# Token embedding, gated scan mixer and top-1 routed expert feed-forward

A Trainium2 kernel in raw Bass, and a series of changes to it. Each change is traced through the code, then its result is given.

The kernel embeds 4096 tokens in G = 8 groups of 512, runs a gated complex scan mixer on each group, routes every token to one of 8 experts and applies that expert's feed-forward layer. In the first phase the Pool, tensor and vector queues each walk a loop with index i, in which several groups are in flight at different stages. Counting semaphores such as `x2_made`, `pos_made` and `d_factors` carry one increment per group and order the engines, while two-slot buffers such as `row` and `H` are indexed by `g % 2`. Rows are scattered by expert into `sorted_rows` in DRAM. A plan of SLOTS = 40 tiles then drives a second phase, in which `pipeline` overlaps the feed-forward stages and Pool's `put` scatters the results to the output.

## The inputs

The reference program's inputs, by name, type and shape:

~~~text
x: int32 [16, 256]
L0_tok_W: float32 [128, 50257]
L0_tok_b: float32 [128]
L0_attn_omega: float32 [128]
L0_attn_log_gamma: float32 [128]
L0_attn_dt: float32 []
L0_attn_W_psi: float32 [256, 128]
L0_attn_b_psi: float32 [256]
L0_attn_W_phi: float32 [256, 128]
L0_attn_b_phi: float32 [256]
L0_attn_W_bs: float32 [128, 128]
L0_attn_b_bs: float32 [128]
L0_attn_W_btx: float32 [128, 128]
L0_attn_b_btx: float32 [128]
L0_attn_W_bth: float32 [128, 256]
L0_attn_b_bth: float32 [128]
L0_attn_w_gate: float32 [1, 128]
L0_attn_b_gate: float32 [1]
L0_attn_tau: float32 [1]
L0_attn_beta: float32 [1]
L0_attn_mimo_w: float32 [16, 8, 8]
L0_attn_band_idx: int32 [4, 32]
L0_ffn_Ws: float32 [128, 8]
L0_ffn_bs: float32 [8]
L0_ffn_W1: float32 [8, 128, 512]
L0_ffn_b1: float32 [8, 512]
L0_ffn_W2: float32 [8, 512, 128]
L0_ffn_b2: float32 [8, 128]
~~~

## The kernel

This version passes the check below. Parts that the changes do not touch are left out, as marked.

~~~python
from contextlib import ExitStack
import numpy as np
import concourse.bass as bass
from concourse import mybir
ALU = mybir.AluOpType
ACT = mybir.ActivationFunctionType
AX = mybir.AxisListType
F32 = mybir.dt.float32
I32 = mybir.dt.int32
P = 128
BATCH, SEQ, D = 16, 256, 128
T = BATCH * SEQ
TILES = T // P
GT = 4
GN = GT * P
GB = GN // SEQ
G = T // GN
BANDS = 4
BW = D // BANDS
E = 8
F = 512
FC = F // P
REGION = T + P
DUMMY = E * REGION
SLOTS = TILES + E
RC = D + 4
LN_EPS = 1e-5
NORM_EPS2 = 1e-24
TWO_PI = 2.0 * np.pi
PI_A = 6.28125
PI_B = float(np.float32(TWO_PI - PI_A))
PI_C = float(TWO_PI - PI_A - PI_B)
ROUND = 12582912.0
W_PSI, W_PHI, W_BS, W_BTX, W_BTH, W_GATE, W_MIMO, W_PHIN = 0, 2, 4, 5, 6, 8, 9, 10
NW = 12
(C_BPSI, C_BPHI, C_BBS, C_BBTX, C_BBTH, C_OMEGA, C_LGAM, C_DT, C_BGATE, C_TAU, C_BETA) = (0, 2, 4, 5, 6, 7, 8, 9, 10, 11, 12)
NC = 13
K_ADT, K_NR, K_R, K_NBG, K_BT, K_TINV, K_BETA, K_RL, K_T = range(9)
def lm_tower(nc, ids, emb, emb_b, wcat, vecs, band, gate_ws, gate_bs, w1, b1, w2, b2, out):
    sorted_rows = nc.dram_tensor("sorted_rows", [DUMMY + P, RC], F32, kind="Internal").ap()
    out_rows = out.rearrange("b l d -> (b l) d")
    with ExitStack() as ctx:
        def sb(name, shape, dt=F32):
            return ctx.enter_context(nc.sbuf_tensor(name, shape, dt))
        def sem(name):
            return ctx.enter_context(nc.semaphore(name))
        bank = [ctx.enter_context(nc.psum_tensor(f"bank{i}", [P, 512], F32)) for i in range(8)]
        idx = sb("idx", [P, TILES], I32)
        embb = sb("embb", [P, D])
        W = sb("W", [P, NW, P])
# ... lines 51 to 102 left out
        H = sb("H", [P, 2, 2, GN])
        hsq = sb("hsq", [P, 2, GN])
        xp = sb("xp", [P, 4, GN])
        NSTAT = 10
# ... lines 107 to 127 left out
        mp = sb("mp", [P, 8, E])
        mcmp = sb("mcmp", [P, E, TILES])
        mcmp2 = sb("mcmp2", [P, SLOTS, E])
        mt = sb("mt", [P, 8, SLOTS])
        iota_s = sb("iota_s", [P, SLOTS])
        plan = sb("plan", [P, 2 * SLOTS + E], I32)
        hb, hg, hT = rot[:, 0:2, :], rot[:, 2:4, :], u[:, :, :]
        y2, y2T, yb, yo = (g_s[:, r, c:c + 2 * P].rearrange("p (a b) -> p a b", b=P)
# ... lines 136 to 138 left out
        names = (
# ... lines 140 to 145 left out
            "h2_stats d_factors x2_made x2_turned x2T_made router_logits shifted8 exps8 onehot_made "
            "ranks_made pos_made scattered0 scattered1 "
            "plan_made padded rows_in0 rows_in1 rows_in2 rows_in3 rows_in4 rows_in5 rows_in6 rows_in7 "
            "y2_made y2_turned y2T_made hidden hidden_b hidden_g hidden_turned hT_made y_sum y_made "
            "put0 put1 put_ticks y_steps rows_ready "
            "pool_steps act_steps dve_steps f_act_steps").split()
        S = {n: sem(n) for n in names}
        class Steps:
            def __init__(self, eng, name):
                self.eng, self.sem, self.n = eng, S[name], 0
            def go(self, ins):
                self.n += 1
                ins.then_inc(self.sem, 1)
            def wait(self):
                self.eng.wait_ge(self.sem, self.n)
            def __call__(self, ins):
                self.go(ins)
                self.wait()
        def bc(ap, axis, shape):
            return ap.unsqueeze(axis).broadcast_to(shape)
        def rsqrt(step, eng, y, v, t):
            step(eng.tensor_scalar(y.bitcast(I32), v.bitcast(I32), -0.5, 1597463007.0, ALU.mult, ALU.add))
            for _ in range(3):
                step(eng.tensor_tensor(t, y, y, ALU.mult))
                step(eng.tensor_tensor(t, t, v, ALU.mult))
                step(eng.tensor_scalar(t, t, -0.5, 1.5, ALU.mult, ALU.add))
                step(eng.tensor_tensor(y, y, t, ALU.mult))
        def tiles(buf, g):
            return buf[:, g * GT:(g + 1) * GT]
        def at(buf, i):
            if isinstance(i, int):
                return buf[:, i, :]
            return buf[:, bass.ds(i, 1), :].rearrange("p a b -> p (a b)")
        def expert(eng, t):
            return eng.value_load(plan[0:1, t:t + 1] if isinstance(t, int) else plan[0:1, bass.ds(t, 1)],
                                  min_val=0, max_val=E - 1)
        def pipeline(eng, stages):
            first, last = 4, SLOTS - 2
            def slot(t, k, whole):
                for lead, stage in stages:
                    if whole or 0 <= t + k + lead < SLOTS:
                        stage(t + k + lead, (k + lead) % 2)
            for t in range(-2, first, 2):
                for k in range(2):
                    slot(t, k, False)
            with eng.Fori(first, last - 1, 2) as t:
                for k in range(2):
                    slot(t, k, True)
            for t in range(last, SLOTS + 4, 2):
                for k in range(2):
                    slot(t, k, False)
        b4 = lambda ap: ap.rearrange("p (b t) -> p b t", b=GB)
        block = ctx.enter_context(nc.Block())
        @block.sync
        def _(sp):
            sp.dma_start(idx[:, :], ids).then_inc(S["idx_in"], 16)
# ... lines 202 to 214 left out
            for e in range(E):
                r = sp.value_load(plan[0:1, 2 * SLOTS + e:2 * SLOTS + e + 1], min_val=0, max_val=DUMMY - P)
                sp.dma_start(sorted_rows[bass.ds(r, P), :], padrow[:, :]).then_inc(S["padded"], 16)
            sp.wait_ge(S["padded"], 16 * (E + 1))
            for k in range(2):
                sp.wait_ge(S[f"scattered{k}"], 16 * GT * (G // 2))
            def load(t, k):
                r = sp.value_load(plan[0:1, bass.ds(SLOTS + t, 1)], min_val=0, max_val=DUMMY)
                sp.dma_start(at(xr, t), sorted_rows[bass.ds(r, P), :]).then_inc(S[f"rows_in{k}"], 16)
            for k in range(8):
                load(k, k)
            with sp.Fori(8, SLOTS - 7, 8) as t:
                for k in range(8):
                    sp.wait_ge(S[f"rows_in{k}"], 2 * t)
                    sp.sem_inc(S["rows_ready"], 1)
                    load(t + k, k)
            for k in range(8):
                sp.wait_ge(S[f"rows_in{k}"], 2 * SLOTS)
                sp.sem_inc(S["rows_ready"], 1)
            for k in range(2):
                sp.wait_ge(S[f"put{k}"], 16 * SLOTS // 2)
        @block.gpsimd
        def _(pool):
# ... lines 238 to 240 left out
            def gather(g):
                for t in range(g * GT, (g + 1) * GT):
                    pool.indirect_dma_start(
                        out=feat[:, t, :], out_offset=None, in_=emb,
                        in_offset=bass.IndirectOffsetOnAxis(ap=idx[:, t:t + 1], axis=0),
                    ).then_inc(S[f"gathered{g % 2}"], 16)
            gather(0)
            step(pool.memset(padrow[:, :], 0.0))
            pool.memset(padrow[:, D + 3:D + 4], float(T)).then_inc(S["pads_made"], 1)
            kw = dict(allow_small_or_imprecise_dtypes=True)
            step(pool.memset(ones[:, :], 1.0))
            step(pool.memset(ident[:, :], 0.0))
            step(pool.memset(upper[:, :], 1.0))
            step(pool.affine_select(out=ident[:, :], in_=ident[:, :], compare_op=ALU.not_equal, fill=1.0,
                                    base=0, pattern=[[-1, P]], channel_multiplier=1))
            step(pool.affine_select(out=upper[:, :], in_=upper[:, :], compare_op=ALU.is_gt, fill=0.0,
                                    base=0, pattern=[[1, P]], channel_multiplier=-1))
            step(pool.iota(iota_p[:, :], pattern=[[0, 1]], base=0, channel_multiplier=1, **kw))
            step(pool.iota(iota_t[:, :], pattern=[[1, SEQ]], base=0, channel_multiplier=0, **kw))
            step(pool.iota(iota_s[:, :], pattern=[[1, SLOTS]], base=0, channel_multiplier=0, **kw))
            step(pool.iota(tokid[:, :], pattern=[[P, TILES]], base=0, channel_multiplier=1, **kw))
            step(pool.iota(expb[:, :], pattern=[[REGION, E]], base=0, channel_multiplier=0, **kw))
            step(pool.iota(eights[:, :], pattern=[[-1, E]], base=E, channel_multiplier=0, **kw))
# ... lines 264 to 271 left out
            def z_factors(g):
                p = g % 2
                pool.wait_ge(S["z_stats"], g + 1)
                if g >= 2:
                    pool.wait_ge(S["xn_made"], g - 1)
                mean, var = mvz[:, p, :, 0], mvz[:, p, :, 1]
                a, v, y, t = (zs[:, k, :, :] for k in range(4))
                step(tt(a[:, 0, :], mean, mean, ALU.mult))
                step(tt(a[:, 0, :], a[:, 0, :], var, ALU.add))
                step(ts(v[:, 0, :], a[:, 0, :], float(D), NORM_EPS2, ALU.mult, ALU.max))
                step(ts(v[:, 1, :], v[:, 0, :], LN_EPS, 0.0, ALU.mult, ALU.add))
                step(tt(v[:, 1, :], v[:, 1, :], var, ALU.add))
                rsqrt(step, pool, y, v, t)
                step(tt(a[:, 1, :], mean, y[:, 1, :], ALU.mult))
                step(ts(zout[:, p, 2, :], a[:, 1, :], -1.0, 0.0, ALU.mult, ALU.add))
                pool.tensor_copy(zout[:, p, 0:2, :], y).then_inc(S["z_factors"], 1)
            full = [P, GT, 2, BANDS]
            B = lambda k: bt_[:, k, :, :, :]
# ... lines 290 to 293 left out
            def bands_a(g):
                pool.wait_ge(S["stats_copied"], g + 1)
                if g == 0:
                    pool.wait_ge(S["setup_made"], 1)
                s1, s2, x12, x34, q = (st[:, :, 2 * k:2 * k + 2, 0:BANDS] for k in range(5))
                v, t2 = v2(1), v2(3)
                step(ts(m, st[:, :, 0:2, BANDS], 1.0 / D, 0.0, ALU.mult, ALU.add))
                step(ts(v, st[:, :, 2:4, BANDS], 1.0 / D, 0.0, ALU.mult, ALU.add))
                step(tt(t2, m, m, ALU.mult))
                step(tt(v, v, t2, ALU.subtract))
                step(ts(v, v, 0.0, None, ALU.max))
                step(ts(v, v, 36.0 * LN_EPS, None, ALU.add))
                rsqrt(step, pool, r, v, t2)
                Q = B(5)
                step(tt(Q, q, bc(bq[:, :, :], 1, full), ALU.add))
                ta, tb = B(6), B(7)
                step(tt(ta, Q, mB, ALU.mult))
                step(tt(ta, x12, ta, ALU.subtract))
                step(tt(ta, ta, rB, ALU.mult))
                step(tt(tb[:, :, 0, :], Q[:, :, 1, :], mB[:, :, 0, :], ALU.mult))
                step(tt(tb[:, :, 1, :], Q[:, :, 0, :], mB[:, :, 1, :], ALU.mult))
                step(tt(tb, x34, tb, ALU.subtract))
                step(tt(tb, tb, rB, ALU.mult))
                step(tt(al[:, :, 0, :], ta[:, :, 0, :], ta[:, :, 1, :], ALU.add))
                step(tt(al[:, :, 1, :], tb[:, :, 0, :], tb[:, :, 1, :], ALU.subtract))
                d, nm = B(9), B(10)
                step(ts(nm, mB, float(BW), 0.0, ALU.mult, ALU.add))
                step(ts(d, s1, 2.0, 0.0, ALU.mult, ALU.add))
                step(tt(d, d, nm, ALU.subtract))
                step(tt(d, d, mB, ALU.mult))
                step(tt(d, s2, d, ALU.subtract))
                step(tt(d, d, rB, ALU.mult))
                step(tt(d, d, rB, ALU.mult))
                step(tt(dens, d[:, :, 0, :], d[:, :, 1, :], ALU.add))
                sq, a2, ab, t4, vm, mx = B(12), v4(13), v4(14), v4(15), v4(16), v4(17)
                step(tt(sq, al, al, ALU.mult))
                step(tt(a2, sq[:, :, 0, :], sq[:, :, 1, :], ALU.add))
                step(ts(vm, a2, 1e-30, None, ALU.max))
                rsqrt(step, pool, ab, vm, t4)
                step(tt(ab, ab, a2, ALU.mult))
                step(ts(ab, ab, kv[:, K_TINV:K_TINV + 1], None, ALU.mult))
                for o, a, b in ((mx[:, :, 0:2], ab[:, :, 0:2], ab[:, :, 2:4]),
                                (mx[:, :, 2:3], mx[:, :, 0:1], mx[:, :, 1:2])):
                    step(tt(o, a, b, ALU.subtract))
                    step(ts(o, o, 0.0, None, ALU.max))
                    step(tt(o, o, b, ALU.add))
                tt(e4[:, 0, :, :], ab, mx[:, :, 2:3].broadcast_to([P, GT, BANDS]), ALU.subtract)\
                    .then_inc(S["logits4"], 1)
            def bands_b(g):
                pool.wait_ge(S["exps4"], g + 1)
                ex4, sm, ck, fn, mf, yt = e4[:, 1, :, :], v4(18), v4(13), B(12), B(10), v4(19)
                step(tt(sm[:, :, 0:2], ex4[:, :, 0:2], ex4[:, :, 2:4], ALU.add))
                step(tt(sm[:, :, 2:3], sm[:, :, 0:1], sm[:, :, 1:2], ALU.add))
                y_, t_ = yt[:, :, 0:1], yt[:, :, 1:2]
                rsqrt(step, pool, y_, sm[:, :, 2:3], t_)
                step(tt(t_, y_, y_, ALU.mult))
                step(tt(ck, ex4, t_.broadcast_to([P, GT, BANDS]), ALU.mult))
                step(ts(ck, ck, float(BANDS) / BW, None, ALU.mult))
                step(tt(fn, al, bc(ck, 2, full), ALU.mult))
                step(ts(dens, dens, kv[:, K_BETA:K_BETA + 1], None, ALU.mult))
                step(tt(fn[:, :, 0, :], fn[:, :, 0, :], dens, ALU.add))
                step(tt(fn, fn, rB, ALU.mult))
                step(tt(mf, fn, mB, ALU.mult))
                if g >= 1:
                    pool.wait_ge(S["t12_turned"], g)
                step(ts(t12[:, :, 0:BANDS], fn[:, :, 0, :], 1.0, 0.0, ALU.mult, ALU.add))
                step(ts(t12[:, :, BANDS:2 * BANDS], fn[:, :, 1, :], -1.0, 0.0, ALU.mult, ALU.add))
                tt(t12[:, :, 2 * BANDS:], mf[:, :, 1, :], mf[:, :, 0, :], ALU.subtract).then_inc(S["t12_made"], 1)
            def d_factors(g):
                p = g % 2
                pool.wait_ge(S["h2_stats"], g + 1)
                mean, var = mvd[:, :, 0], mvd[:, :, 1]
                v, y, t = (ds_[:, k, :] for k in range(3))
                step(ts(v, var, LN_EPS, None, ALU.add))
                rsqrt(step, pool, y, v, t)
                step(tt(t, mean, y, ALU.mult))
                step(pool.tensor_copy(row[:, p, :, D:D + 1], y.unsqueeze(2)))
                step(ts(row[:, p, :, D + 1:D + 2], t.unsqueeze(2), -1.0, 0.0, ALU.mult, ALU.add))
                pool.tensor_copy(row[:, p, :, D + 3:D + 4], tiles(tokid, g).unsqueeze(2)).then_inc(S["d_factors"], 1)
            def scatter(g):
                p = g % 2
                pool.wait_ge(S["pos_made"], g + 1)
                for j in range(GT):
                    pool.indirect_dma_start(
                        out=sorted_rows, out_offset=bass.IndirectOffsetOnAxis(ap=posi[:, p, j:j + 1], axis=0),
                        in_=row[:, p, j, :], in_offset=None,
                    ).then_inc(S[f"scattered{p}"], 16)
            z_factors(0)
            z_factors(1)
            for i in range(G + 4):
                if i + 2 < G:
                    pool.wait_ge(S[f"gathered{i % 2}"], 16 * GT * (i // 2 + 1))
                    gather(i + 2)
                if 0 <= i - 2 < G:
                    bands_a(i - 2)
                    bands_b(i - 2)
                if 0 <= i - 2 < G:
                    d_factors(i - 2)
                if i + 2 < G:
                    z_factors(i + 2)
                if 0 <= i - 3 < G:
                    scatter(i - 3)
            def put(t, k):
                pool.wait_ge(S["put_ticks"], t)
                pool.wait_ge(S["y_made"], t + 1)
                tt(tick[:, :], ones[:, 0:1], ones[:, 0:1], ALU.mult).then_inc(S["put_ticks"], 1)
                pool.indirect_dma_start(
                    out=out_rows, out_offset=bass.IndirectOffsetOnAxis(ap=yid[:, k, :], axis=0),
                    in_=yo[:, k, :], in_offset=None, bounds_check=T - 1, oob_is_err=False,
                ).then_inc(S[f"put{k}"], 16)
            with pool.Fori(0, SLOTS - 1, 2) as t:
                for k in range(2):
                    put(t + k, k)
        @block.scalar
        def _(act):
            A = act.activation
            step = Steps(act, "act_steps")
            act.wait_ge(S["setup_in"], 80)
            A(kv[:, K_T:K_T + 1], vec[:, C_LGAM:C_LGAM + 1], ACT.Exp).then_inc(S["lgam_exp"], 1)
            act.wait_ge(S["decay_log"], 1)
            A(kv[:, K_R:K_R + 1], kv[:, K_RL:K_RL + 1], ACT.Exp).then_inc(S["tables_made"], 1)
            act.wait_ge(S["angles_made"], 1)
            A(tab[:, 0:2, :], ang[:, :, :], ACT.Sin).then_inc(S["tables_made"], 1)
            A(tab[:, 2, :], ang[:, 0, :], ACT.Sin).then_inc(S["tables_made"], 1)
            def xT_copy(g):
                act.wait_ge(S["xn_turned"], g + 1)
                if g >= 2:
                    act.wait_ge(S["stats_sum"], g - 1)
                A(xT[:, g % 2, :], bank[6][:, :], ACT.Copy).then_inc(S["xT_made"], 1)
# ... lines 423 to 479 left out
            def gelu(t, k):
                act.wait_ge(S["hidden_b"], t + 1)
                if not (isinstance(t, int) and t < 2):
                    act.wait_ge(S["hidden_turned"], t - 1)
                A(hg[:, k, :], hb[:, k, :], ACT.Gelu).then_inc(S["hidden_g"], 1)
            def hT_copy(t, k):
                act.wait_ge(S["hidden_turned"], t + 1)
                if not (isinstance(t, int) and t < 2):
                    act.wait_ge(S["y_sum"], t - 1)
                A(hT[:, k, :], bank[4 + k][:, :], ACT.Copy).then_inc(S["hT_made"], 1)
            pipeline(act, ((0, gelu), (-2, hT_copy)))
        @block.tensor
        def _(pe):
# ... lines 493 to 503 left out
            def turn(dst, src, done):
                for j in range(GT):
                    last = pe.transpose(dst[:, j * P:(j + 1) * P], src[:, j, :], ident[:, :])
                last.then_inc(S[done], 1)
            def z_turn(g):
                pe.wait_ge(S["xn_made"], g + 1)
                if g >= 2:
                    pe.wait_ge(S["bth_read"], g - 1)
                turn(bank[6], xn, "xn_turned")
            z_turn(0)
            pe.wait_ge(S["setup_made"], 1)
            for i in range(G + 4):
# ... lines 516 to 532 left out
                        last = mm(bank[r][:, :], W[:, W_PSI + r, :], x, start=True, stop=True)
                    last.then_inc(S["psi_proj"], 1)
                    if i >= 3:
                        pe.wait_ge(S["h2_stats"], i - 2)
                    mm(bank[2][:, :], W[:, W_GATE, :], x, start=True, stop=True).then_inc(S["gate_proj"], 1)
                    if i >= 3:
                        pe.wait_ge(S["x2T_made"], i - 2)
                    mm(bank[3][:, :], W[:, W_BS, :], x, start=True, stop=True).then_inc(S["bs_proj"], 1)
                if 0 <= i - 1 < G:
                    g = i - 1
                    if g >= 1:
                        pe.wait_ge(S["prod_made"], g)
                    for r in range(2):
                        last = mm(bank[4 + r][:, :], W[:, W_PHI + r, :], xT[:, g % 2, :], start=True, stop=True)
                    last.then_inc(S["phi_proj"], 1)
                if 0 <= i - 2 < G:
                    g = i - 2
                    pe.wait_ge(S["t12_made"], g + 1)
                    if g >= 2:
                        pe.wait_ge(S["pos_made"], g - 1)
                    for j in range(GT):
                        last = pe.transpose(bank[7][0:3 * BANDS, j * P:(j + 1) * P], t12[:, j, :], ident[:, :])
                    last.then_inc(S["t12_turned"], 1)
                    pe.wait_ge(S["t12_copied"], g + 1)
                    if i < G:
                        pe.wait_ge(S["psi_read"], i + 1)
                    for r in range(2):
                        last = mm(bank[r][:, :], selT[:, r, :], t12T[:, :], start=True, stop=True)
                    last.then_inc(S["spread"], 1)
                    pe.wait_ge(S["uu_made"], g + 1)
                    if i < G:
                        pe.wait_ge(S["gate_exp"], i + 1)
                    for j in range(GT):
                        c = slice(j * P, (j + 1) * P)
                        for r in range(2):
                            mm(bank[2][:, c], uu[:, r, c], W[:, W_MIMO, :], start=(r == 0), stop=False)
                        last = mm(bank[2][:, c], t12T[:, c], mimoC[:, :], start=False, stop=True)
                    last.then_inc(S["mixed"], 1)
# ... lines 571 to 580 left out
                        for k, s in enumerate(srcs):
                            o = (j * NSTAT + k) * (BANDS + 1)
                            rhs = sel5[:, :] if k < 8 else wq[:, k - 8, :]
                            last = mm(bank[7][:, o:o + BANDS + 1], s, rhs, start=True, stop=True)
                    last.then_inc(S["stats_sum"], 1)
                if 0 <= i - 2 < G:
                    g = i - 2
                    pe.wait_ge(S["x2_made"], g + 1)
                    if i < G:
                        pe.wait_ge(S["bs_read"], i + 1)
                    turn(bank[3], x2, "x2_turned")
                if i + 1 < G:
                    z_turn(i + 1)
                if 0 <= i - 3 < G:
                    g = i - 3
                    pe.wait_ge(S["x2T_made"], g + 1)
                    if g + 2 < G:
                        pe.wait_ge(S["stats_copied"], g + 3)
                    if g >= 1:
                        pe.wait_ge(S["pos_made"], g)
                    for j in range(GT):
                        last = mm(bank[7][:, j * E:(j + 1) * E], x2T[:, g % 2, j * P:(j + 1) * P], gws[:, :],
                                  start=True, stop=True)
                    last.then_inc(S["router_logits"], 1)
                    pe.wait_ge(S["onehot_made"], g + 1)
                    for j in range(GT + 1):
                        o = bank[7][:, j * E:(j + 1) * E]
                        for s in range(j):
                            last = mm(o, ones[:, :], oh[:, s, :], start=(s == 0), stop=(s == j - 1 and j == GT))
                        if j < GT:
                            last = mm(o, upper[:, :], oh[:, j, :], start=(j == 0), stop=True)
                    last.then_inc(S["ranks_made"], 1)
            pe.wait_ge(S["weights_in"], 64)
            pe.wait_ge(S["plan_made"], 1)
            def x_turn(t, k):
                pe.wait_ge(S["y2_made"], t + 1)
                if not (isinstance(t, int) and t < 2):
                    pe.wait_ge(S["y2T_made"], t - 1)
                pe.transpose(bank[k][:, 0:P], y2[:, k, :], ident[:, :]).then_inc(S["y2_turned"], 1)
            def up(t, k):
                pe.wait_ge(S["y2T_made"], t + 1)
                if not (isinstance(t, int) and t < 2):
                    pe.wait_ge(S["hidden_b"], t - 1)
                e = expert(pe, t)
                mm(bank[2 + k][:, :], y2T[:, k, :], at(w1s, e), start=True, stop=True).then_inc(S["hidden"], 1)
            def h_turn(t, k):
                pe.wait_ge(S["hidden_g"], t + 1)
                if not (isinstance(t, int) and t < 2):
                    pe.wait_ge(S["hT_made"], t - 1)
                for c in range(FC):
                    last = pe.transpose(bank[4 + k][:, c * P:(c + 1) * P], hg[:, k, c * P:(c + 1) * P], ident[:, :])
                last.then_inc(S["hidden_turned"], 1)
            def down(t, k):
                pe.wait_ge(S["hT_made"], t + 1)
                if not (isinstance(t, int) and t < 2):
                    pe.wait_ge(S["y_made"], t - 1)
                e = expert(pe, t)
# ... lines 638 to 643 left out
        def _(dve):
# ... lines 645 to 649 left out
            dve.wait_ge(S["consts_made"], 1)
            step(ts(kc(K_ADT), col(C_DT), -1.0, None, ALU.mult))
            step.go(tt(kc(K_ADT), kc(K_ADT), col(C_DT), ALU.max))
            step.go(ts(kc(K_NBG), col(C_BGATE), -1.0, None, ALU.mult))
            step.go(tt(kc(K_BT), col(C_BBTX), col(C_BBTH), ALU.add))
            step.go(ts(kc(K_BETA), col(C_BETA), 1.0 / BW, None, ALU.mult))
            step.go(ts(kc(K_TINV), col(C_TAU), 1e-4, None, ALU.max))
            step.wait()
            step(dve.reciprocal(kc(K_TINV), kc(K_TINV)))
            step.go(ts(kc(K_TINV), kc(K_TINV), 1.0 / BW, None, ALU.mult))
            dve.wait_ge(S["lgam_exp"], 1)
            step(tt(kc(K_RL), kc(K_T), kc(K_ADT), ALU.mult))
            ts(kc(K_RL), kc(K_RL), -1.0, None, ALU.mult).then_inc(S["decay_log"], 1)
            step(ts(ang[:, 1, :], iota_t[:, :], kc(K_ADT), col(C_OMEGA), ALU.mult, ALU.mult))
            step.go(cp(ang[:, 0, :], ang[:, 1, :]))
            step.go(ts(rnd[:, 0, :], ang[:, 1, :], 1.0 / TWO_PI, 0.25, ALU.mult, ALU.add))
            step.go(ts(rnd[:, 1, :], ang[:, 1, :], 1.0 / TWO_PI, None, ALU.mult))
            step.wait()
            step(ts(rnd[:, :, :], rnd[:, :, :], ROUND, None, ALU.add))
            step(ts(rnd[:, :, :], rnd[:, :, :], -ROUND, None, ALU.add))
            for part in (PI_A, PI_B, PI_C):
                step(stt(ang[:, :, :], rnd[:, :, :], -part, ang[:, :, :], ALU.mult, ALU.add))
            step(ts(ang[:, 0, :], ang[:, 0, :], np.pi / 2, None, ALU.add))
            ts(ang[:, :, :], ang[:, :, :], 3.1415925, -3.1415925, ALU.min, ALU.max).then_inc(S["angles_made"], 1)
            step(cp(bandf[:, :], bandi[:, :]))
            step(ts(bandf[:, :], bandf[:, :], iota_p[:, 0:1], None, ALU.is_equal))
            step(dve.tensor_reduce(sel5[:, 0:BANDS], bandf[:, :].rearrange("p (k w) -> p k w", k=BANDS), AX.X, ALU.add))
            for r in range(2):
                step.go(ts(bphib[:, r, :], ones[:, :], col(C_BPHI + r), None, ALU.mult))
            for s in range(3):
                step.go(cp(selz[:, s, s * BANDS:(s + 1) * BANDS], sel5[:, 0:BANDS]))
# ... lines 681 to 691 left out
            def z_stats(g):
                p = g % 2
                dve.wait_ge(S[f"gathered{p}"], 16 * GT * (g // 2 + 1))
                f = tiles(feat, g)
                step(tt(f, f, bc(embb[:, :], 1, [P, GT, D]), ALU.add))
                if g >= 2:
                    dve.wait_ge(S["z_factors"], g - 1)
                for j in range(GT):
                    step.go(dve.bn_stats(bnz[:, p, j, :], f[:, j, :]))
                step.wait()
                for j in range(GT):
                    last = dve.bn_aggr(mvz[:, p, j, :], bnz[:, p, j, :])
                    if j < GT - 1:
                        step.go(last)
                last.then_inc(S["z_stats"], 1)
            def z_rows(g):
                p = g % 2
                dve.wait_ge(S["z_factors"], g + 1)
                if g >= 1:
                    dve.wait_ge(S["xn_turned"], g)
                f = tiles(feat, g)
                for j in range(GT):
                    last = ts(xn[:, j, :], f[:, j, :], zout[:, p, 1, j:j + 1], zout[:, p, 2, j:j + 1],
                              ALU.mult, ALU.add)
                    step.go(last)
                step.wait()
                for j in range(GT):
                    last = ts(f[:, j, :], f[:, j, :], zout[:, p, 0, j:j + 1], None, ALU.mult)
                    if j < GT - 1:
                        step.go(last)
                last.then_inc(S["xn_made"], 1)
            cs = lambda k: bc(tab[:, k, :], 1, [P, GB, SEQ])
            def cs2(k):
                return bc(tab[:, k:k + 2, :], 2, [P, 2, GB, SEQ])
            def psi_turn(g):
                p = g % 2
                dve.wait_ge(S["psi_proj"], g + 1)
                for k, (r, c) in enumerate(((0, 0), (1, 1), (1, 0), (0, 1))):
                    last = stt(b4(rot[:, k, :]), b4(bank[r][:, :]), col(C_BPSI + r), cs(c), ALU.add, ALU.mult)
                    if k < 3:
                        step.go(last)
                last.then_inc(S["psi_read"], 1)
                dve.wait_ge(S["psi_read"], g + 1)
                step.wait()
                step.go(tt(psi[:, p, 0, :], rot[:, 0, :], rot[:, 1, :], ALU.add))
                step(tt(psi[:, p, 1, :], rot[:, 2, :], rot[:, 3, :], ALU.subtract))
            def scan(g, k, made, w_made, dst, t0, turned=None):
                p = g % 2
                dve.wait_ge(S[made], g + 1)
# ... lines 741 to 744 left out
                dve.wait_ge(S[w_made], g + 1)
                step(tt(u[:, :, :], psi[:, p, :, :], bc(wg[:, :], 1, [P, 2, GN]), ALU.mult))
                step(dve.tensor_tensor_scan(g_s[:, :, :].rearrange("p a b -> p (a b)"),
                                            decay[:, :, :].rearrange("p a b -> p (a b)"),
# ... lines 749 to 752 left out
                step.wait()
                if k == 0 and g >= 1:
                    dve.wait_ge(S["bth_proj"], g)
                for r in range(2):
# ... lines 757 to 761 left out
            def scout(g):
                scan(g, 0, "sp1_made", "w1_made", hprev, 1).then_inc(S["hprev_made"], 1)
            def main_scan(g):
                scan(g, 1, "sp2_made", "w2_made", hpad, 2)
                step.wait()
                tap = lambda k: hpad[:, :, 2 - k:2 - k + SEQ]
                f4 = fir[:, :, :].rearrange("p r (b t) -> p (r b) t", b=GB)
                h4 = H[:, g % 2, :, :].rearrange("p r (b t) -> p (r b) t", b=GB)
                step(stt(f4, tap(1), 4.0, tap(0), ALU.mult, ALU.add))
                if g >= 2:
                    dve.wait_ge(S["stats_sum"], g - 1)
                tt(h4, f4, tap(2), ALU.add).then_inc(S["H_made"], 1)
            def products(g):
                dve.wait_ge(S["H_made"], g + 1)
                dve.wait_ge(S["phi_proj"], g + 1)
                if g >= 1:
                    dve.wait_ge(S["stats_sum"], g)
                for k, (hr, pr) in enumerate(((0, 0), (1, 1), (0, 1), (1, 0))):
                    last = stt(xp[:, k, :], bank[4 + pr][:, :], col(C_BPHI + pr), H[:, g % 2, hr, :], ALU.add, ALU.mult)
                    if k < 3:
                        step.go(last)
                last.then_inc(S["prod_made"], 1)
            def weigh(g):
                dve.wait_ge(S["spread"], g + 1)
                if g >= 1:
                    dve.wait_ge(S["mixed"], g)
                step.go(tt(uu[:, 0, :], H[:, g % 2, 0, :], bank[0][:, :], ALU.mult))
                tt(uu[:, 1, :], H[:, g % 2, 1, :], bank[1][:, :], ALU.mult).then_inc(S["uu_made"], 1)
            def residual(g):
                p = g % 2
                dve.wait_ge(S["mixed"], g + 1)
                if g >= 2:
                    dve.wait_ge(S[f"scattered{p}"], 16 * GT * (g // 2))
                h2 = row[:, p, :, 0:D]
                step(tt(h2, tiles(feat, g), bank[2][:, :].rearrange("p (a b) -> p a b", a=GT), ALU.add))
                for j in range(GT):
                    step.go(dve.bn_stats(bnd[:, j, :], h2[:, j, :]))
                step.wait()
                if g >= 1:
                    dve.wait_ge(S["d_factors"], g)
                for j in range(GT):
                    last = dve.bn_aggr(mvd[:, j, :], bnd[:, j, :])
                    if j < GT - 1:
                        step.go(last)
                last.then_inc(S["h2_stats"], 1)
            def x2_rows(g):
                p = g % 2
                dve.wait_ge(S["d_factors"], g + 1)
                if g >= 1:
                    dve.wait_ge(S["x2_turned"], g)
                for j in range(GT):
                    last = ts(x2[:, j, :], row[:, p, j, 0:D], row[:, p, j, D:D + 1], row[:, p, j, D + 1:D + 2],
                              ALU.mult, ALU.add)
                    if j < GT - 1:
                        step.go(last)
                last.then_inc(S["x2_made"], 1)
            def route(g):
                p = g % 2
                dve.wait_ge(S["router_logits"], g + 1)
                e3 = [P, GT, E]
                first, pick, best = lt[:, 1, :, :], lt[:, 2, :, :], lt[:, 3, :, :]
                step(tt(lg[:, :, :], bank[7][:, 0:GT * E].rearrange("p (a b) -> p a b", a=GT),
                        bc(gbs[:, :], 1, e3), ALU.add))
                step(dve.tensor_reduce(lm[:, 0, :], lg[:, :, :], AX.X, ALU.max))
                tt(lt[:, 0, :, :], lg[:, :, :], bc(lm[:, 0, :], 2, e3), ALU.subtract).then_inc(S["shifted8"], 1)
                step(tt(pick, lg[:, :, :], bc(lm[:, 0, :], 2, e3), ALU.is_ge))
                step(tt(first, pick, bc(eights[:, :], 1, e3), ALU.mult))
                step(dve.tensor_reduce(lm[:, 1, :], first, AX.X, ALU.max))
                tt(oh[:, :, :], first, bc(lm[:, 1, :], 2, e3), ALU.is_equal).then_inc(S["onehot_made"], 1)
                dve.wait_ge(S["exps8"], g + 1)
                step(dve.tensor_reduce(lm[:, 2, :], ex[:, :, :], AX.X, ALU.add))
                step(dve.reciprocal(row[:, p, :, D + 2:D + 3], lm[:, 2, :].unsqueeze(2)))
                a, b = pos[:, 0, :, :], pos[:, 1, :, :]
                step(tt(base[:, 1, :], base[:, 0, :], expb[:, :], ALU.add))
                dve.wait_ge(S["ranks_made"], g + 1)
                dve.wait_ge(S["onehot_made"], g + 1)
                step.go(tt(a, bank[7][:, 0:GT * E].rearrange("p (a b) -> p a b", a=GT), bc(base[:, 1, :], 1, e3), ALU.add))
                step.wait()
                step.go(tt(base[:, 0, :], base[:, 0, :], bank[7][:, GT * E:(GT + 1) * E], ALU.add))
                step(tt(b, a, oh[:, :, :], ALU.mult))
                step(dve.tensor_reduce(lm[:, 3, :], b, AX.X, ALU.add))
                cp(posi[:, p, :], lm[:, 3, :]).then_inc(S["pos_made"], 1)
            z_stats(0)
            z_stats(1)
            z_rows(0)
            for i in range(G + 4):
                if 0 <= i < G:
                    psi_turn(i)
                if 0 <= i - 1 < G:
                    main_scan(i - 1)
                if 0 <= i - 2 < G:
                    weigh(i - 2)
                if 0 <= i - 1 < G:
                    products(i - 1)
                if 0 <= i - 2 < G:
                    residual(i - 2)
                if 0 <= i < G:
                    scout(i)
                if 0 <= i - 2 < G:
                    x2_rows(i - 2)
                if i + 1 < G:
                    z_rows(i + 1)
                if i + 2 < G:
                    z_stats(i + 2)
                if 0 <= i - 3 < G:
                    route(i - 3)
            n_e = base[:, 0, :]
            begun, ends, starts = (mp[:, k, :] for k in range(3))
            full = [P, E, TILES]
            step.go(cp(mcmp[:, :, :], bc(n_e, 2, full)))
            step.go(ts(mp[:, 4, :], expb[:, :], 0.0, 1.0, ALU.mult, ALU.add))
            step.wait()
            step(ts(mt[:, 7, 0:TILES], iota_s[:, 0:TILES], float(P), None, ALU.mult))
            step(tt(mcmp[:, :, :], mcmp[:, :, :], bc(mt[:, 7, 0:TILES], 1, full), ALU.is_gt))
            step(dve.tensor_reduce(begun, mcmp[:, :, :], AX.X, ALU.add))
            step(dve.tensor_tensor_scan(ends, mp[:, 4, :], begun, 0.0, ALU.mult, ALU.add))
            step(tt(starts, ends, begun, ALU.subtract))
            fs = [P, SLOTS, E]
            step(tt(mcmp2[:, :, :], bc(iota_s[:, :], 2, fs), bc(starts, 1, fs), ALU.is_ge))
            step(dve.tensor_reduce(mt[:, 0, :], mcmp2[:, :, :], AX.X, ALU.add))
            step(ts(mt[:, 0, :], mt[:, 0, :], -1.0, None, ALU.add))
            step(tt(mcmp2[:, :, :], mcmp2[:, :, :], bc(starts, 1, fs), ALU.mult))
            step(dve.tensor_reduce(mt[:, 1, :], mcmp2[:, :, :], AX.X, ALU.max))
            step(tt(mt[:, 2, :], iota_s[:, :], mt[:, 1, :], ALU.subtract))
            step(ts(mt[:, 2, :], mt[:, 2, :], float(P), None, ALU.mult))
            step(stt(mt[:, 3, :], mt[:, 0, :], float(REGION), mt[:, 2, :], ALU.mult, ALU.add))
            step(ts(mt[:, 4, :], iota_s[:, :], ends[:, E - 1:E], None, ALU.is_ge))
            step(ts(mt[:, 5, :], mt[:, 3, :], -1.0, float(DUMMY), ALU.mult, ALU.add))
            step(tt(mt[:, 5, :], mt[:, 5, :], mt[:, 4, :], ALU.mult))
            step(tt(mt[:, 3, :], mt[:, 3, :], mt[:, 5, :], ALU.add))
            step(tt(mp[:, 5, :], n_e, expb[:, :], ALU.add))
            step.go(cp(plan[:, 0:SLOTS], mt[:, 0, :]))
            step.go(cp(plan[:, SLOTS:2 * SLOTS], mt[:, 3, :]))
            step.wait()
            cp(plan[:, 2 * SLOTS:], mp[:, 5, :]).then_inc(S["plan_made"], 1)
            dve.wait_ge(S["plan_made"], 1)
            dve.wait_ge(S["weights_in"], 64)
            def f_in(t, k):
                dve.wait_ge(S["rows_ready"], t + 1)
                if not (isinstance(t, int) and t < 2):
                    dve.wait_ge(S["y2_turned"], t - 1)
                ts(y2[:, k, :], at(xr, t)[:, 0:D], at(xr, t)[:, D:D + 1], at(xr, t)[:, D + 1:D + 2], ALU.mult, ALU.add)\
                    .then_inc(S["y2_made"], 1)
            def f_turned(t, k):
                dve.wait_ge(S["y2_turned"], t + 1)
                if not (isinstance(t, int) and t < 2):
                    dve.wait_ge(S["hidden"], t - 1)
                cp(y2T[:, k, :], bank[k][:, 0:P]).then_inc(S["y2T_made"], 1)
            def f_bias(t, k):
                dve.wait_ge(S["hidden"], t + 1)
                if not (isinstance(t, int) and t < 2):
                    dve.wait_ge(S["hidden_g"], t - 1)
                e = expert(dve, t)
                tt(hb[:, k, :], bank[2 + k][:, :], at(b1s, e), ALU.add).then_inc(S["hidden_b"], 1)
            def f_out(t, k):
                dve.wait_ge(S["y_sum"], t + 1)
                if not (isinstance(t, int) and t < 2):
                    dve.wait_ge(S[f"put{k}"], 8 * (t - k))
                e = expert(dve, t)
                tt(yb[:, k, :], bank[6 + k][:, 0:D], at(b2s, e), ALU.add).then_inc(S["y_steps"], 1)
# ... lines 922 to 926 left out
def kernel(x, L0_tok_W, L0_tok_b, L0_attn_omega, L0_attn_log_gamma, L0_attn_dt, L0_attn_W_psi, L0_attn_b_psi,
           L0_attn_W_phi, L0_attn_b_phi, L0_attn_W_bs, L0_attn_b_bs, L0_attn_W_btx, L0_attn_b_btx, L0_attn_W_bth,
           L0_attn_b_bth, L0_attn_w_gate, L0_attn_b_gate, L0_attn_tau, L0_attn_beta, L0_attn_mimo_w,
           L0_attn_band_idx, L0_ffn_Ws, L0_ffn_bs, L0_ffn_W1, L0_ffn_b1, L0_ffn_W2, L0_ffn_b2):
    import concourse.bacc as bacc
    from concourse.bass_utils import run_bass_kernel_spmd
    lay = np.ascontiguousarray
# ... lines 934 to 950 left out
    arrays = {
        "ids": lay(n(x).reshape(TILES, P).T),
        "emb": lay(n(L0_tok_W).T),
        "emb_b": every(L0_tok_b),
# ... lines 955 to 965 left out
    args = [nc.dram_tensor(f"in_{k}", a.shape, mybir.dt.from_np(a.dtype), kind="ExternalInput").ap()
            for k, a in arrays.items()]
    out = nc.dram_tensor("out", (BATCH, SEQ, D), F32, kind="ExternalOutput").ap()
# ... lines 969 to 972 left out
~~~

## The check

Each version is built for the chip and then run in the instruction-level simulator with its race detector on. The run must end, and the outputs must be finite and agree with the reference within bounds. A version can fail by a data race (a PSUM bank conflict among them), a semaphore race, a deadlock, NaN or inf, wrong values, a read of memory that it has not written, or a refusal by the build. The simulator fills memory that was never written with NaN and refuses most reads of bytes that still belong to an earlier tile.

## Change 1, to the kernel above

~~~diff
--- before.py
+++ after.py
@@ -180,7 +180,7 @@
             return eng.value_load(plan[0:1, t:t + 1] if isinstance(t, int) else plan[0:1, bass.ds(t, 1)],
                                   min_val=0, max_val=E - 1)
         def pipeline(eng, stages):
-            first, last = 4, SLOTS - 2
+            first, last = 6, SLOTS - 2
             def slot(t, k, whole):
                 for lead, stage in stages:
                     if whole or 0 <= t + k + lead < SLOTS:
@@ -394,7 +394,8 @@
                 if 0 <= i - 3 < G:
                     scatter(i - 3)
             def put(t, k):
-                pool.wait_ge(S["put_ticks"], t)
+                if not (isinstance(t, int) and t == 0):
+                    pool.wait_ge(S["put_ticks"], t)
                 pool.wait_ge(S["y_made"], t + 1)
                 tt(tick[:, :], ones[:, 0:1], ones[:, 0:1], ALU.mult).then_inc(S["put_ticks"], 1)
                 pool.indirect_dma_start(
~~~

The change raises `first` in `pipeline` from 4 to 6, so one more pair of slots is unrolled before the loop, and makes `put` skip its `put_ticks` wait when `t` is the Python integer 0. Two things are to be checked: whether every stage still runs once per slot with the buffer parity its semaphore waits assume, and whether each `put` in the `Fori` loop still orders its write of `tick`.

`range(-2, first, 2)` gives t = -2, 0, 2 and 4, the loop takes the even values 6 to 36, and the tail takes 38, 40 and 42. With k = 0 and 1 the sums t + k cover -2 to 43 once each, in the old order; only 4 and 5 move from the loop to integer calls. On the scalar queue `gelu` has lead 0 and `hT_copy` lead -2, so their loop indices span 6 to 37 and 4 to 35, inside 0 to 39 where no guard is needed. At t = 4 `hT_copy` gets 2 and 3, so its `y_sum` wait is still emitted. A stage with any other lead also has its loop start two slots later and end where it did, so its indices stay inside the range they kept before. Every t is even, so `(k + lead) % 2` is the parity of the index, and each slot runs once in its own half.

`put` is called as `put(t + k, k)` inside `pool.Fori(0, SLOTS - 1, 2)`. There t is a loop register, so `isinstance(t, int)` is false and the wait on `put_ticks` is emitted for both k. Each call adds 1, so call t waits for the t writes of `tick` before it.

Verdict: it passes the check.

Result: the version passed the check.

## Change 2, on top of change 1

~~~diff
--- before.py
+++ after.py
@@ -402,7 +402,9 @@
                     out=out_rows, out_offset=bass.IndirectOffsetOnAxis(ap=yid[:, k, :], axis=0),
                     in_=yo[:, k, :], in_offset=None, bounds_check=T - 1, oob_is_err=False,
                 ).then_inc(S[f"put{k}"], 16)
-            with pool.Fori(0, SLOTS - 1, 2) as t:
+            for k in range(2):
+                put(k, k)
+            with pool.Fori(2, SLOTS - 1, 2) as t:
                 for k in range(2):
                     put(t + k, k)
         @block.scalar
~~~

The change issues the first two `put` calls with integer arguments ahead of the Pool loop and starts that loop at slot 2. Two things are to be checked: whether the write of `tick` in `put(0, 0)` needs no earlier wait and the later ones wait on `put_ticks`, and whether the peeled calls and the loop together cover each slot once, so `put0` and `put1` reach the awaited totals.

`put(0, 0)` has the integer 0, so its `put_ticks` wait is left out. In the version it starts from, the first trip asked that counter for 0 increments, which any count meets, so no ordering is lost. The operand `ones` was finished by `step(pool.memset(ones[:, :], 1.0))`, which waits for its own increment. `put(1, 1)` fails the test `t == 0` and waits for 1. In the loop t is a register, so calls 2 and 3 of the first trip wait for 2 and 3. Each write of `tick` follows all earlier ones.

`pool.Fori(2, SLOTS - 1, 2)` runs t = 2 to 38, which is 19 trips and 38 calls, and the peeled pair makes 40. Slots 0, 2, ..., 38 use k = 0 and slots 1, 3, ..., 39 use k = 1, so each of `put0` and `put1` receives 20 times 16 = 320. The sync queue awaits `16 * SLOTS // 2`, also 320. `f_out` at slot 2 waits for `put0` at 8 * 2 = 16, which `put(0, 0)` supplies. Each slot is stored once and the totals are met.

Verdict: it passes the check.

Result: the version passed the check.

## Change 3, to the kernel above

~~~diff
--- before.py
+++ after.py
@@ -828,6 +828,9 @@
                 step(tt(first, pick, bc(eights[:, :], 1, e3), ALU.mult))
                 step(dve.tensor_reduce(lm[:, 1, :], first, AX.X, ALU.max))
                 tt(oh[:, :, :], first, bc(lm[:, 1, :], 2, e3), ALU.is_equal).then_inc(S["onehot_made"], 1)
+            def place(g):
+                p = g % 2
+                e3 = [P, GT, E]
                 dve.wait_ge(S["exps8"], g + 1)
                 step(dve.tensor_reduce(lm[:, 2, :], ex[:, :, :], AX.X, ALU.add))
                 step(dve.reciprocal(row[:, p, :, D + 2:D + 3], lm[:, 2, :].unsqueeze(2)))
@@ -844,35 +847,35 @@
             z_stats(0)
             z_stats(1)
             z_rows(0)
-            for i in range(G + 4):
+            for i in range(G + 5):
+                if 0 <= i - 4 < G:
+                    route(i - 4)
+                if 0 <= i - 3 < G:
+                    weigh(i - 3)
                 if 0 <= i < G:
                     psi_turn(i)
+                if 0 <= i - 4 < G:
+                    place(i - 4)
+                if 0 <= i - 3 < G:
+                    residual(i - 3)
+                    x2_rows(i - 3)
                 if 0 <= i - 1 < G:
                     main_scan(i - 1)
-                if 0 <= i - 2 < G:
-                    weigh(i - 2)
-                if 0 <= i - 1 < G:
                     products(i - 1)
-                if 0 <= i - 2 < G:
-                    residual(i - 2)
                 if 0 <= i < G:
                     scout(i)
-                if 0 <= i - 2 < G:
-                    x2_rows(i - 2)
                 if i + 1 < G:
                     z_rows(i + 1)
                 if i + 2 < G:
                     z_stats(i + 2)
-                if 0 <= i - 3 < G:
-                    route(i - 3)
             n_e = base[:, 0, :]
             begun, ends, starts = (mp[:, k, :] for k in range(3))
             full = [P, E, TILES]
             step.go(cp(mcmp[:, :, :], bc(n_e, 2, full)))
             step.go(ts(mp[:, 4, :], expb[:, :], 0.0, 1.0, ALU.mult, ALU.add))
             step.wait()
-            step(ts(mt[:, 7, 0:TILES], iota_s[:, 0:TILES], float(P), None, ALU.mult))
-            step(tt(mcmp[:, :, :], mcmp[:, :, :], bc(mt[:, 7, 0:TILES], 1, full), ALU.is_gt))
+            step(ts(mt[:, 6, 0:TILES], iota_s[:, 0:TILES], float(P), None, ALU.mult))
+            step(tt(mcmp[:, :, :], mcmp[:, :, :], bc(mt[:, 6, 0:TILES], 1, full), ALU.is_gt))
             step(dve.tensor_reduce(begun, mcmp[:, :, :], AX.X, ALU.add))
             step(dve.tensor_tensor_scan(ends, mp[:, 4, :], begun, 0.0, ALU.mult, ALU.add))
             step(tt(starts, ends, begun, ALU.subtract))
~~~

The change splits `route` into `route` and `place`, reorders the vector loop with several calls one iteration later, and moves a planning scratch row from `mt[:, 7]` to `mt[:, 6]`. Two things are to be checked: whether `psi_proj` and `ranks_made` can be reached without a later `x2_made` from the waiting vector queue, and whether `H[:, g % 2]` still holds group `g` when `weigh` reads it.

`psi_turn(3)` waits for `psi_proj` to reach 4, and the tensor queue issues that fourth projection in its iteration 3. Ahead of it, late in tensor iteration 2, stands `pe.wait_ge(S["x2_made"], g + 1)` with g = 0. Its one increment comes from `x2_rows(0)`, which the new vector loop first calls at i = 3, behind `psi_turn(3)`. So `psi_proj` stays at 3 and `x2_made` at 0: the vector queue waits for tensor iteration 3, and the tensor queue waits for a row behind that very wait.

`ranks_made` closes another circle: `place(0)` at i = 4 needs tensor iteration 3 to pass its wait for `x2_made` 2, while `x2_rows(1)` comes after `place(0)`. The stop at i = 3 is met first.

`main_scan(g + 2)` rewrites `H[:, g % 2]` in vector iteration g + 3, which begins its work on group g with `weigh(g)`. Between them `residual(g)` waits for `mixed`, posted after the tensor queue saw `uu_made`. `H` is therefore intact, but both queues stand still at `psi_turn(3)` and the wait for `x2_made`.

Verdict: it deadlocks.

Result: the version deadlocked.

~~~text
DeadlockException: Deadlock detected!
simulate(): machine quiescent with 22 timeline(s) still parked — deadlock:
  core 0 I-1012: parked on SemWait { wait: SyncWait { sync_type: semaphore, id: 148, ant_name: Some("h2_stats"), wait_mode: sem_ge_imm, wait_value: Some(1), wait_reg: None }, receive_overhead_ns: 35 }
  core 0 I-1014: parked on DeviceAcquire { device: Engine { engine: Pool, component: WAIT_STAGE }, role: OTHER, parts: DeviceParts { mask: 65535, mode: 0 } }
  core 0 I-1016: parked on DeviceAcquire { device: Engine { engine: Pool, component: WAIT_STAGE }, role: OTHER, parts: DeviceParts { mask: 65535, mode: 0 } }
  core 0 I-1018: parked on DeviceAcquire { device: Engine { engine: Pool, component: WAIT_STAGE }, role: OTHER, parts: DeviceParts { mask: 65535, mode: 0 } }
[cut]
~~~
